# A change to a kernel

A Trainium2 kernel in raw Bass. Each change is traced through the code before it is run; then its result is given, and at the end why.

## The inputs

From the reference program:

~~~python
kernel_name = 'mk_hybrid_d2_jaxref_r8_3f3c28'
~~~

The reference program's inputs, by name, type and shape:

~~~text
L0_attn_a_x: float32 [4, 1024, 128]
L0_attn_a_W_in: float32 [128, 128]
L0_attn_a_b_in: float32 [128]
L0_attn_a_log_A: float32 [16, 8]
L0_attn_a_B_p: float32 [16, 8]
L0_attn_a_C_p: float32 [16, 8]
L0_attn_a_W_out: float32 [128, 128]
L0_attn_a_b_out: float32 [128]
L0_attn_a_gamma: float32 [128]
L0_attn_a_beta: float32 [128]
L0_attn_b_Wq: float32 [128, 128]
L0_attn_b_bq: float32 [128]
L0_attn_b_Wk: float32 [128, 128]
L0_attn_b_bk: float32 [128]
L0_attn_b_Wv: float32 [128, 128]
L0_attn_b_bv: float32 [128]
L0_ffn_gate: float32 [128, 8]
L0_ffn_experts_w1: float32 [8, 128, 512]
L0_ffn_experts_w2: float32 [8, 512, 128]
L0_ffn_experts_w3: float32 [8, 128, 512]
L1_attn_a_Wq: float32 [128, 128]
L1_attn_a_bq: float32 [128]
L1_attn_a_Wk: float32 [128, 128]
L1_attn_a_bk: float32 [128]
L1_attn_a_Wv: float32 [128, 128]
L1_attn_a_bv: float32 [128]
L1_attn_a_Wp: float32 [128, 128]
L1_attn_a_bp: float32 [128]
L1_attn_a_rel_bias_table: float32 [32, 16]
L1_attn_b_w_qkv: float32 [128, 3072]
L1_attn_b_w_out: float32 [1024, 128]
L1_attn_b_ln_g: float32 [128]
L1_attn_b_ln_b: float32 [128]
L1_attn_b_mem_beta: float32 [1, 16, 1, 1]
L1_ffn_w_router: float32 [128, 4]
L1_ffn_w_v: float32 [4, 128, 1024]
L1_ffn_w_proj: float32 [4, 512, 128]
~~~

## The kernel

This version passes the check below. Parts that the changes do not touch are left out, as marked.

~~~python
from contextlib import ExitStack
import concourse.bass as bass
from concourse import mybir
F32 = mybir.dt.float32
U32 = mybir.dt.uint32
I32 = mybir.dt.int32
ALU = mybir.AluOpType
ACT = mybir.ActivationFunctionType
AX_X = mybir.AxisListType.X
P = 128
BATCH, SEQ = 4, 1024
NT = BATCH * SEQ // P
# ... lines 13 to 19 left out
    def sb(self, name, shape, dt=F32):
        return self.ctx.enter_context(self.nc.sbuf_tensor(f"{self.prefix}_{name}", shape, dt))
    def ps(self, name, shape, dt=F32):
# ... lines 23 to 43 left out
def bc(ap, k):
    return ap.unsqueeze(1).to_broadcast([ap.shape[0], k, ap.shape[1]])
def bl(ap, n):
    return ap.unsqueeze(2).to_broadcast([ap.shape[0], ap.shape[1], n])
# ... lines 48 to 79 left out
def ssm_layer(nc, g, x, w_in_t, b_in, log_a, b_p, c_p, w_out_t, b_out, gamma, beta):
    with ExitStack() as ctx:
# ... lines 82 to 93 left out
        so, ro, nbo = s.sb("so", [P, 2, CT]), s.sb("ro", [P, 2, CT]), s.sb("nbo", [P, 2, CT])
# ... lines 95 to 101 left out
        made, params_turned, params_ready, e_ready, setup = (s.sem(n) for n in ("made", "params_turned", "params_ready", "e_ready", "setup"))
# ... lines 103 to 110 left out
        with nc.Block() as block:
# ... lines 112 to 123 left out
            def _(pool):
# ... lines 125 to 133 left out
                for c in range(NC_ - 1):
                    u = c % 2
                    pool.wait_ge(z_ready, c + 1)
                    nc.gpsimd.tensor_tensor(zg[:, u], z[:, u], bc(rows[:, 0, :], CT), ALU.mult).then_inc(zg_ready, 1)
# ... lines 138 to 140 left out
                    nc.gpsimd.tensor_tensor(t[:, u], zg[:, u], bc(rows[:, 1, :], CT), ALU.add).then_inc(t_ready, 1)
# ... lines 142 to 211 left out
            def _(pe):
# ... lines 213 to 224 left out
                def output_bias(c):
                    if c >= 2:
                        pe.wait_ge(z_ready, c - 1)
                    nc.tensor.matmul(ps_o[c % 2][:], g.ones[0:1, :], bc(brow[:], CT),
                                     start=True, stop=False, skip_group_check=True)
                def output(c):
                    pe.wait_ge(y_ready, c + 1)
                    for k in range(CT):
                        last = nc.tensor.matmul(ps_o[c % 2][:, k, :], y[:, c % 2, k * P:k * P + P], woc[:], start=False, stop=True,
                                                skip_group_check=True)
# ... lines 235 to 256 left out
            def _(dve):
# ... lines 258 to 272 left out
                def constants():
# ... lines 274 to 281 left out
                    nc.vector.tensor_copy(decay[:], cols[:, 4:5].to_broadcast([P, CHUNK])).then_inc(setup, 1)
# ... lines 283 to 307 left out
                def gamma_and_beta(c):
# ... lines 309 to 311 left out
                    nc.vector.tensor_tensor(zg[:, c % 2], z[:, c % 2], bc(rows[:, 0, :], CT), ALU.mult).then_inc(zg_ready, 1)
                    dve.wait_ge(zg_ready, c + 1)
                    nc.vector.tensor_tensor(t[:, c % 2], zg[:, c % 2], bc(rows[:, 1, :], CT), ALU.add).then_inc(t_ready, 1)
# ... lines 315 to 351 left out
def expert_layer(nc, g, name, experts, top, weights, gate_w, up_of, down, result=None):
# ... lines 353 to 356 left out
    SLOTS = K + E - 1
# ... lines 358 to 362 left out
    with ExitStack() as ctx:
# ... lines 364 to 389 left out
        held, past_mid, tok, second, spare = (s.sb(n, [P, SLOTS]) for n in ("held", "past_mid", "tok", "second", "spare"))
# ... lines 391 to 401 left out
        ps = s.ps("ps", [P, 8, 512])
# ... lines 403 to 409 left out
        S = {n: s.sem(n) for n in names}
# ... lines 411 to 422 left out
        with nc.Block() as block:
# ... lines 424 to 469 left out
                pool.sem_inc(S["made"], 1)
# ... lines 471 to 560 left out
            def _(pe):
# ... lines 562 to 612 left out
                def up(n, first, bank):
                    for j in range(IB):
                        last = nc.tensor.matmul(ps[:, bank, j * P:j * P + P], up_w[:, n % WS, first + j * P:first + j * P + P], xst[:, n % 2, :], start=True, stop=True)
# ... lines 616 to 644 left out
            def _(dve):
# ... lines 646 to 656 left out
                for b in range(2):
                    dve.wait_ge(S["lg_turned"], b + 1)
                    half = slice(b * (NT // 2), b * (NT // 2) + NT // 2)
                    for r in range(top):
                        here = lg[:, half] if r else ps_l[:, half]
                        if r:
                            ch.link(nc.vector.scalar_tensor_tensor(lg[:, half], hot[:, 0, half], -3.0e38, ps_l[:, half], ALU.mult, ALU.add))
                        ch.link(nc.vector.tensor_reduce(best[:, r, half], here, AX_X, ALU.max))
                        ch.link(nc.vector.tensor_tensor(is_best[:, half], here, bl(best[:, r, half], E), ALU.is_equal))
                        ch.link(nc.vector.tensor_tensor(is_best[:, half], is_best[:, half], bc(countdown[:], NT // 2), ALU.mult))
                        ch.link(nc.vector.tensor_reduce(first[:, half], is_best[:, half], AX_X, ALU.max))
                        ch.link(nc.vector.tensor_tensor(hot[:, r, half], bc(countdown[:], NT // 2), bl(first[:, half], E), ALU.is_equal))
# ... lines 669 to 699 left out
                ch.link(nc.vector.tensor_tensor(past[:], bl(slot_id[0:1, :], E), bc(done[0:1], SLOTS), ALU.is_ge))
# ... lines 701 to 711 left out
                ch.link(nc.vector.scalar_tensor_tensor(tok[:], held[:], float(MID), past_mid[:], ALU.add, ALU.add))
                nc.vector.tensor_copy(token_at[:], tok[:]).then_inc(S["table_ready"], 1)
                ch.link(nc.vector.scalar_tensor_tensor(spare[:], held[:], 0.0, spare_row[:], ALU.is_equal, ALU.mult))
                if top == 2:
                    ch.link(nc.vector.tensor_scalar(second[:], codes[:, 1], 0.0, float(TOKENS), ALU.not_equal, ALU.mult))
                    ch.link(nc.vector.tensor_tensor(tok[:], tok[:], second[:], ALU.add))
                nc.vector.tensor_tensor(result_at[:], tok[:], spare[:], ALU.add).then_inc(S["place_ready"], 1)
# ... lines 719 to 768 left out
def landmark_layer(nc, g, wq, bq, wk, bk, wv, bv):
# ... lines 770 to 775 left out
    with ExitStack() as ctx:
# ... lines 777 to 792 left out
        loaded, made, spread = (s.sem(n) for n in ("loaded", "made", "spread"))
# ... lines 794 to 802 left out
        with nc.Block() as block:
# ... lines 804 to 864 left out
            def _(pe):
# ... lines 866 to 879 left out
                def sum_tile(n):
                    b, t = n // TB, n % TB
                    bank = ps_sum[:, b % 2, :]
# ... lines 883 to 886 left out
                    nc.tensor.matmul(bank[:, 0:P], kk[:, n % 4, :], k3[:, n % 4, :], start=(t == 0), stop=(t == TB - 1), skip_group_check=True)
                    nc.tensor.matmul(bank[0:LM, P:2 * P], avg[:, WIN - PER * t:WIN - PER * t + LM], kk[:, n % 4, :],
                                     start=False, stop=(t == TB - 1), skip_group_check=True)
# ... lines 890 to 1017 left out
def causal_layer(nc, g, wq, bq, wk, bk, wv, bv, wp, bp, table, wq_sw, bq_sw, wk_sw, bk_sw, rope, onehot):
    H, D = 16, 8
    TB = SEQ // P
    NP = 3
    KD = NP * NP * D
# ... lines 1023 to 1026 left out
    SCALE = 1.0 / D ** 0.5
# ... lines 1028 to 1049 left out
    def halves_of(b):
        return [slice(0, CHUNK), slice(CHUNK, SEQ)] if b == 0 else [slice(0, SEQ)]
# ... lines 1052 to 1138 left out
    with ExitStack() as ctx:
# ... lines 1140 to 1157 left out
        vp = s.sb("vp", [P, 2, TB, H, D + 1])
# ... lines 1159 to 1171 left out
        ps = s.ps("ps", [P, 8, 512])
        dram_bias = nc.dram_tensor("scratch_bias", (H, 384), F32).ap()
        dram_toeplitz = nc.dram_tensor("scratch_toeplitz", (H, P, W2), F32).ap()
        dram_pieces = [nc.dram_tensor("scratch_q_piece", (2, NP, D, 2, H, CHUNK), BF).ap(), nc.dram_tensor("scratch_k_piece", (2, D, NP, H, SEQ), BF).ap()]
# ... lines 1176 to 1206 left out
        with nc.Block() as block:
            @block.sync
            def _(sp):
# ... lines 1210 to 1233 left out
                def stack(u):
# ... lines 1235 to 1239 left out
                    heads = slice(gr * G4, gr * G4 + G4)
                    q_rows = dram_pieces[0][b % 2].rearrange("a d c h t -> (a d) c h t")[:, :, heads]
                    k_rows = dram_pieces[1][b % 2].rearrange("d c h t -> (d c) h t")[:, heads]
                    for c in range(2):
                        sp.dma_start(queries[0:KD, u % 3, c], q_rows[:, c].unsqueeze(1).to_broadcast([NP * D, NP, G4, CHUNK])).then_inc(stacks_loaded[u % 3], 16)
                    for a in range(NP):
                        sp.dma_start(stacks[a * NP * D:(a + 1) * NP * D, u % 3, 1], k_rows).then_inc(stacks_loaded[u % 3], 16)
# ... lines 1247 to 1259 left out
            def _(pool):
# ... lines 1261 to 1268 left out
                nc.gpsimd.memset(vp[:, :, :, :, D:D + 1], 1.0).then_inc(filled, 1)
# ... lines 1270 to 1289 left out
                for b in range(BATCH):
# ... lines 1291 to 1298 left out
                    nc.gpsimd.tensor_tensor(xb, xb, bc(bias_row[:], TB), ALU.add).then_inc(x_biased, 1)
# ... lines 1300 to 1303 left out
            def _(act):
                nc.scalar.activation(norm_std[:], g.MV[:, :, 1], ACT.Sqrt, bias=g.eps[:, 0:1]).then_inc(std_ready, 1)
                def turn_bias(gr, n):
                    heads = slice(gr * G4 // 2, gr * G4 // 2 + G4 // 2)
# ... lines 1308 to 1330 left out
                def values(b, n):
                    act.wait_ge(slot_filled, n + 1)
                    nc.scalar.activation(vp[:, b % 2, :, :, 0:D], slot(n).rearrange("p a (t h d) -> p (a t) h d", t=CT, d=D), ACT.Copy).then_inc(vp_ready, 1)
                    act.wait_ge(vp_ready, b + 1)
                    act.sem_inc(slot_free[n % 2], 1)
                def scores(u, bi, j0):
                    lo, mid, hi = span(*blocks[bi])
                    c0 = blocks[bi][0] * CHUNK
                    for j in range(j0, j0 + 2):
# ... lines 1340 to 1348 left out
                        nc.scalar.activation(pt[:, i % 8, lo - c0:hi - c0], ps[:, tile_bank(i), lo - c0:hi - c0], ACT.Exp, scale=SCALE).then_inc(p_ready, 1)
# ... lines 1350 to 1362 left out
            def _(pe):
# ... lines 1364 to 1420 left out
                def scores(u, bi, j0):
# ... lines 1422 to 1431 left out
                    for j in range(j0, j0 + 2):
# ... lines 1433 to 1435 left out
                        last = nc.tensor.matmul(ps[:, tile_bank(i), lo - c0:hi - c0], stacks[:, u % 3, 1, j, kt * P:kt * P + P], queries[:, u % 3, q4, j, lo - c0:hi - c0],
                                                start=True, stop=(lo == mid or by_vector(bi, j)), skip_group_check=True)
                        if lo < mid and not by_vector(bi, j):
                            for k in range(NP):
                                last = nc.tensor.matmul(ps[:, tile_bank(i), lo - c0:mid - c0], ident_bf[:], bias_kp[:, k, (u % NG * G4 + j) // 2, lo - kt * P:mid - kt * P],
                                                        start=False, stop=(k == NP - 1), skip_group_check=True)
                        last.then_inc(st_ready, 1)
                def products(u, bi):
# ... lines 1444 to 1452 left out
                    for j in range(G4):
                        i = u * NS + bi * G4 + j
                        pe.wait_ge(p_ready, i + 1)
                        nc.tensor.matmul(ps[32 * j:32 * j + D + 1, 7, lo - c0:hi - c0], vp[:, b % 2, kt, gr * G4 + j, :], pt[:, i % 8, lo - c0:hi - c0],
                                         start=(kt == 0), stop=(kt == 4 * q4 + 3), skip_group_check=True).then_inc(pv_done, 1)
# ... lines 1458 to 1480 left out
            def _(dve):
# ... lines 1482 to 1486 left out
                def turn_x(b, n):
                    if b == 0:
# ... lines 1489 to 1498 left out
                        nc.vector.tensor_copy(bv_wide[:], bv_col.to_broadcast([P, P])).then_inc(bv_spread, 1)
# ... lines 1500 to 1533 left out
                def turn_bias(gr, n):
                    heads = slice(gr * G4 // 2, gr * G4 // 2 + G4 // 2)
# ... lines 1536 to 1561 left out
                    lo, mid, _ = span(q4, kt)
                    c0 = q4 * CHUNK
                    if by_vector(bi, j0 + 1):
                        i = u * NS + bi * G4 + j0 + 1
                        dve.wait_ge(st_ready, i + 1)
                        tile = ps[:, tile_bank(i), lo - c0:mid - c0]
                        nc.vector.tensor_tensor(tile, tile, bias_kd[:, (u % NG * G4 + j0) // 2, lo - kt * P:mid - kt * P], ALU.add).then_inc(bias_added, 1)
                def join(u, hf):
                    if u:
                        dve.wait_ge(mp_ready, 2 * u + hf - 1)
                    cols = slice(hf * HALF, hf * HALF + HALF)
                    nc.vector.tensor_tensor(m_all[:, cols], m_near[:, u % 2, cols], m_far[:, u % 2, cols], ALU.max).then_inc(m_ready, 1)
                def lower(u, hf, n):
                    dve.wait_ge(slot_filled, n + 1)
                    if u or hf:
                        dve.wait_ge(mp_loaded, (2 * u + hf) * 16 * NP)
                    turned = slot_row(n)[0:HALF, 0:P]
                    ch.link(nc.vector.tensor_scalar(m_piece[:, 0, :], turned, -1.0, None, ALU.mult))
                    ch.mark(nc.vector.scalar_tensor_tensor(m_rest[:], turned, -1.0, m_piece[:, 0, :], ALU.mult, ALU.subtract))
                    ch.wait()
                    dve.sem_inc(slot_free[n % 2], 1)
                    ch.link(nc.vector.tensor_copy(m_piece[:, 1, :], m_rest[:]))
                    nc.vector.tensor_tensor(m_piece[:, 2, :], m_rest[:], m_piece[:, 1, :], ALU.subtract).then_inc(mp_ready, 1)
                def gather_y(u, n):
                    b, gr = u // NG, u % NG
                    dve.wait_ge(slot_filled, n + 1)
                    if gr == 0 and b:
                        dve.wait_ge(oT_ready, b)
                    turned = slot_row(n).rearrange("p (t j d) -> p t j d", t=TB, j=G4)
                    ch.link(nc.vector.reciprocal(yrs[:], turned[:, :, :, D]))
                    nc.vector.tensor_tensor(yy[:, :, gr * G4 * D:gr * G4 * D + G4 * D].rearrange("p t (j d) -> p t j d", d=D),
                                            turned[:, :, :, 0:D], yrs[:].unsqueeze(3).to_broadcast([P, TB, G4, D]), ALU.mult).then_inc(yy_ready, 1)
                    dve.wait_ge(yy_ready, u + 1)
                    dve.sem_inc(slot_free[n % 2], 1)
                def out(b, n):
                    dve.wait_ge(slot_filled, n + 1)
                    dve.wait_ge(x_biased, b + 1)
                    xb = g.X[:, b * TB:b * TB + TB, :]
                    nc.vector.tensor_tensor(xb, slot_row(n).rearrange("p (t d) -> p t d", t=TB), xb, ALU.add).then_inc(x_added, 1)
                    dve.wait_ge(x_added, b + 1)
                    dve.sem_inc(slot_free[n % 2], 1)
                    if b == BATCH - 1:
                        for k in range(TB + 1):
                            row_stats(b, k)
                def row_stats(b, k):
                    if k < TB:
                        nc.vector.bn_stats(raw[:, k, :], g.X[:, b * TB + k, :]).then_inc(stats_made, 1)
                    if 1 <= k <= TB:
                        dve.wait_ge(stats_made, b * TB + k)
                        nc.vector.bn_aggr(g.MV[:, b * TB + k - 1, :], raw[:, k - 1, :])
                walk(turn_x=turn_x, project=project, split=split, top=top, values=values, turn_bias=turn_bias, join=join, lower=lower, scores=scores, gather_y=gather_y, out=out, row_stats=row_stats)
        s.clear()
def memory_layer(nc, g, wq, wk, wv, w_out, ln_g, ln_b, mem_beta, rope):
    H, D, SEG = 16, 64, 32
    W = SEQ // SEG
    QH = 4
    NQ = H // QH
    PB = QH // 2
    SCALE = D ** -0.5
    E1 = D + 1
    SC = 2 * PB * E1
    UP, OT = 4, 192
    N = W * NQ
    LEARNED = N - NQ
    GROUP = 4 * NQ
    with ExitStack() as ctx:
        s = Scope(nc, ctx, "im")
        norm = Norm(nc, g, s)
        w2 = s.sb("w2", [P, 2, H // 2, P])
        wv_s = s.sb("wv", [P, H * D])
        wo = s.sb("wo", [P, H // 2, P])
        lncol = s.sb("lncol", [P, 2])
        cs = s.sb("cs", [P, 2, SEG])
        mask = s.sb("mask", [P, PB, SEG])
        gate = s.sb("gate", [P, 3, H])
        xn = s.sb("xn2", [P, 2, CT, P])
        XT = s.sb("xt_all", [P, W, BATCH * SEG])
        ee, rr, below = s.sb("ee", [P, 4 * P]), s.sb("rr", [P, 4 * P]), s.sb("below", [P, 4 * P])
# ... lines 1640 to 1645 stand in the diff
        uu = s.sb("uu", [P, 2, QH, E1])
        rd, dn = s.sb("rd", [P, QH]), s.sb("dn", [P, QH])
        s1 = s.sb("s1", [P, QH, SEG])
        pe_, pn, pt = s.sb("pe_", [P, QH, SEG]), s.sb("pn", [P, QH, SEG]), s.sb("pt", [P, QH, SEG])
        pt_e = s.sb("pt_e", [P, 2, QH, BATCH, SEG])
        own, share, own_g = s.sb("own", [P, BATCH, SEG]), s.sb("share", [P, H]), s.sb("own_g", [P, NQ, QH, BATCH, SEG])
        nm, sm, rs = s.sb("nm", [P, QH]), s.sb("sm", [P, 2, QH]), s.sb("rs", [P, QH])
        m1 = s.sb("m1", [P, 2, QH, D])
        oT = s.sb("ot", [P, 2, H // 2, BATCH, 4, SEG])
        raw = s.sb("raw", [P, BATCH, 6])
        ps = s.ps("ps", [P, 8, 512])
        b_qk, b_lift = ps[:, 2, :], ps[:, 3, :]
        b_up = ps[:, UP:UP + BATCH, 0:PB * E1]
# ... lines 1659 to 1669 stand in the diff
        def pairs(ap):
            return ap.rearrange("p (e k) d -> p e k d", e=2)
        def over(ap, n):
            return ap.rearrange("p (e k) -> p e k", e=2).unsqueeze(3).to_broadcast([P, 2, PB, n])
# ... lines 1674 to 1680 stand in the diff
        products, added_in, stats_in = {}, {}, {}
        for p, (i, first) in enumerate(parts):
            for b in range(BATCH):
                slot = GROUP * (i + 1) + 4 + (2 * first + b) // (1 if i < W // 4 - 2 else 2)
                if i == W // 4 - 1:
                    slot = N + 1 + first // PB
                products.setdefault(slot, []).append((p, b))
            added_in[slot + 1] = p
            if p % NQ == NQ - 1 and i < W // 4 - 1:
                for b in range(BATCH):
                    stats_in[slot + 2 + b] = (i, b)
        adds_by = [sum(at <= k for at in added_in) for k in range(N + 7)]
        def idle(*_):
            pass
        with nc.Block() as block:
            @block.sync
            def _(sp):
                sp.dma_start(lncol[:, 0:1], ln_g.rearrange("(p a) -> p a", a=1)).then_inc(S["rows_loaded"], 16)
                sp.dma_start(lncol[:, 1:2], ln_b.rearrange("(p a) -> p a", a=1)).then_inc(S["rows_loaded"], 16)
                sp.dma_start(gate[:, 0, :], mem_beta.rearrange("a h b c -> (a h b c)").partition_broadcast(P)).then_inc(S["gate_loaded"], 16)
                for i, m in enumerate((wq, wk)):
                    sp.dma_start(w2[:, i], m.rearrange("d (n f) -> d n f", f=P)).then_inc(S["loaded"], 16)
# ... lines 1703 to 1720 stand in the diff
                for b in range(BATCH):
                    pool.wait_ge(S["made"], b + 1)
                    nc.gpsimd.affine_select(out=mask[32 * b:32 * b + 32], in_=mask[32 * b:32 * b + 32], compare_op=ALU.is_ge, fill=-1.0e30,
                                            base=0, pattern=[[0, PB], [-1, SEG]], channel_multiplier=1).then_inc(S["made"], 1)
                pool.wait_ge(S["made"], 5)
                nc.gpsimd.memset(mem[:], 0.0).then_inc(S["made"], 1)
                pool.wait_ge(S["made"], 6)
                nc.gpsimd.memset(mem[:, :, :, :, D:E1], 1.0e-6).then_inc(S["made"], 1)
                pool.wait_ge(S["made"], 7)
                nc.gpsimd.memset(uu[:, :, :, D:E1], -1.0).then_inc(S["made"], 1)
                pool.wait_ge(S["made"], 8)
                nc.gpsimd.memset(own[:], 0.0).then_inc(S["made"], 1)
                for b in range(BATCH):
                    pool.wait_ge(S["made"], 9 + b)
                    nc.gpsimd.memset(own[SEG * b:SEG * b + SEG, b, :], 1.0).then_inc(S["made"], 1)
                pool.wait_ge(S["made"], 13)
                nc.gpsimd.memset(mem_by[:], 0.0).then_inc(S["made"], 1)
                pool.wait_ge(S["made"], 14)
# ... lines 1739 to 1744 stand in the diff
                        shape = [P, PB, BATCH, SEG]
                        gated = nc.gpsimd.tensor_tensor(own_g[:, q, e * PB:e * PB + PB], own[:].unsqueeze(1).to_broadcast(shape),
                                                        share[:, q * QH + e:q * QH + QH:2].unsqueeze(2).unsqueeze(3).to_broadcast(shape), ALU.mult)
                gated.then_inc(S["own_gated"], 1)
                pool.wait_ge(S["own_gated"], 1)
                def spread(j):
                    pool.wait_ge(S["pt_ready"], j + 1)
                    if j >= 2:
                        pool.wait_ge(S["weighed"], j - 1)
                    shape = [P, QH, BATCH, SEG]
                    nc.gpsimd.tensor_tensor(pt_e[:, j % 2], pt[:].unsqueeze(2).to_broadcast(shape), own_g[:, j % NQ], ALU.mult).then_inc(S["pte_ready"], 1)
                def surprise(j):
                    pool.wait_ge(S["pn_ready"], j + 1)
                    pool.wait_ge(S["known"], j + 1)
                    pool.wait_ge(S["lifted"], j + 1)
                    new = uu[:, j % 2, :, 0:D]
                    nc.gpsimd.tensor_tensor(new, new, values_of(j), ALU.subtract).then_inc(S["u_ready"], 1)
# ... lines 1762 to 1767 stand in the diff
                def features(k):
                    pool.wait_ge(S["below_exp"], k + 1)
                    if k >= 3:
                        pool.wait_ge(S["recalled"], k - 2)
                    nc.gpsimd.tensor_tensor(el[:, k % 3].rearrange("p a b -> p (a b)"), ee[:], rr[:], ALU.add).then_inc(S["el_ready"], 1)
                for k in range(N + 3):
                    if k < N:
                        features(k)
                    if 0 <= k - 3 < LEARNED:
                        surprise(k - 3)
                    if 0 <= k - 3 < N:
                        spread(k - 3)
                    if k < N:
                        rotate(k)
            @block.scalar
            def _(act):
                norm.act_std(act)
                act.wait_ge(S["rows_loaded"], 32)
                for c in range(2 * BATCH):
                    b, h = c // 2, c % 2
                    act.wait_ge(S["turned"], c + 1)
                    nc.scalar.activation(XT[:, h * 16:h * 16 + 16, b * SEG:b * SEG + SEG], ps[:, 2 + c % 2, :].rearrange("p (w t) -> p w t", t=SEG), ACT.Identity,
                                         scale=lncol[:, 0:1], bias=lncol[:, 1:2]).then_inc(S["xt_ready"], 1)
                act.wait_ge(S["gate_loaded"], 16)
                nc.scalar.activation(gate[:, 1, :], gate[:, 0, :], ACT.Exp, scale=-1.0)
                nc.scalar.activation(gate[:, 2, :], gate[:, 0, :], ACT.Exp).then_inc(S["g_ready"], 1)
                def copy_out(j):
                    act.wait_ge(S["weighed"], j + 1)
                    w, q = j // NQ, j % NQ
                    if j >= 2 * GROUP and j % GROUP == 0:
                        act.wait_ge(S["out_ready"], 4 * NQ * (j // GROUP - 1))
                    nc.scalar.activation(oT[:, w // 4 % 2, q * PB:q * PB + PB, :, w % 4, :], b_ot.rearrange("p n (b t) -> p n b t", t=SEG), ACT.Copy).then_inc(S["ot_copied"], 1)
                def features(k):
                    act.wait_ge(S["proj_ready"], k + 1)
                    if k:
                        act.wait_ge(S["el_ready"], k)
                    nc.scalar.activation(below[:], b_qk, ACT.Relu, scale=-1.0).then_inc(S["below_ready"], 1)
                    nc.scalar.activation(rr[:], b_qk, ACT.Relu).then_inc(S["er_ready"], 1)
                    act.wait_ge(S["below_ready"], k + 1)
                    nc.scalar.activation(ee[:], below[:], ACT.Exp, scale=-1.0).then_inc(S["below_exp"], 1)
                def recall(j):
                    act.wait_ge(S["nm_ready"], j + 1)
                    if j:
                        act.wait_ge(S["pn_ready"], j)
                    for h in range(QH):
                        last = nc.scalar.activation(pe_[:, h, :], s1[:, h, :], ACT.Exp, bias=nm[:, h:h + 1], accum_out=sm[:, j % 2, h:h + 1])
                    last.then_inc(S["p_ready"], 1)
                def lift_out(k):
                    act.wait_ge(S["lift_ready"], k + 1)
                    if k >= NQ:
                        act.wait_ge(S["weighed"], k - NQ + 1)
                    nc.scalar.activation(lift[:, k % NQ].rearrange("p a b -> p (a b)"), b_lift, ACT.Copy).then_inc(S["lifted"], 1)
                for k in range(-1, N + 5):
                    if 0 <= k - 4 < N:
                        copy_out(k - 4)
                    if 0 <= k < N:
                        lift_out(k)
                    if k + 1 < N:
                        features(k + 1)
                    if 0 <= k - 2 < N:
                        recall(k - 2)
            @block.tensor
            def _(pe):
                def for_heads(fn):
                    for blk in range(PB):
                        for b in range(BATCH):
                            for parity in range(2):
                                last = fn(slice(D * parity, D * parity + D), parity, blk, b, slice(SEG * b, SEG * b + SEG))
                    return last
                def for_pairs(fn):
                    for blk in range(PB):
                        for b in range(BATCH):
                            last = fn(blk, b, slice(SEG * b, SEG * b + SEG))
# ... lines 1841 to 1851 stand in the diff
                        pe.wait_ge(S["mem_ready"], min(j + 1, LEARNED))
                    if j:
                        pe.wait_ge(S["ot_copied"], j)
                    pe.wait_ge(S["pte_ready"], j + 1)
                    for n in range(PB):
                        nc.tensor.transpose(ps[:, UP + n, OT:OT + P], m1[:, j % 2, 2 * n:2 * n + 2, :].rearrange("p h d -> p (h d)"), g.ident[:])
                    for n in range(PB):
                        for e in range(2):
                            last = nc.tensor.matmul(ps[D * e:D * e + D, UP + n, OT:OT + P], values_of(j)[:, 2 * n + e, :], pt_e[:, j % 2, PB * e + n].rearrange("p b t -> p (b t)"),
                                                    start=False, stop=True, skip_group_check=True)
# ... lines 1862 to 1867 stand in the diff
                                                                   start=True, stop=True, skip_group_check=True))
                def num(j):
                    q, r = j % NQ, j % 3
                    for_pairs(lambda blk, b, tok: nc.tensor.matmul(ps[tok, 1, blk * 2 * E1:blk * 2 * E1 + 2 * E1], el[:, r, blk, tok], mem_by[:, q, :, b, blk, :],
                                                                   start=True, stop=True, skip_group_check=True)).then_inc(S["recalled"], 1)
                def lift_values(k):
                    q = k % NQ
                    if k:
                        pe.wait_ge(S["lifted"], k)
                    nc.tensor.matmul(b_lift[:, 0:QH * D], XT[:, k // NQ, :], wv_s[:, q * QH * D:(q + 1) * QH * D], start=True, stop=True)
                def project(k):
                    q = k % NQ
                    if k:
                        pe.wait_ge(S["ab_used"], k)
                        pe.wait_ge(S["er_ready"], k)
                    x = XT[:, k // NQ, :]
                    for i in range(2):
                        for n in range(PB):
                            c = (i * PB + n) * P
                            last = nc.tensor.matmul(b_qk[:, c:c + P], w2[:, i, q * PB + n, :], x, start=True, stop=True)
                    last.then_inc(S["proj_ready"], 1)
                def product(k, p, b):
                    i, first = parts[p]
                    pe.wait_ge(S["ot_copied"], GROUP * i + 3 * NQ + first // PB + 1)
                    pe.wait_ge(S["mem_ready"], min(k - 3, LEARNED))
                    if p:
                        pe.wait_ge(S["x_ready"], p)
                    for f in range(first, first + PB):
                        last = nc.tensor.matmul(b_out[:, b // 2, b % 2, :], oT[:, i % 2, f, b].rearrange("p s t -> p (s t)"), wo[:, f, :], start=(f == first), stop=(f == first + PB - 1))
                    last.then_inc(S["out_ready"], 1)
                def learn(j):
                    r = j % 2
                    pe.wait_ge(S["u_ready"], j + 1)
                    pe.wait_ge(S["lifted"], j + 1)
                    if j:
                        pe.wait_ge(S["mem_ready"], j)
                        pe.wait_ge(S["ot_copied"], j)
                    if adds_by[j + 3]:
                        pe.wait_ge(S["x_ready"], adds_by[j + 3])
                    keys = lift[:, j % NQ, 1].rearrange("p (n f) -> p n f", f=P)
                    for blk in range(PB):
                        for parity in range(2):
                            half = slice(D * parity, D * parity + D)
                            for b in range(BATCH):
                                tok = slice(SEG * b, SEG * b + SEG)
                                last = nc.tensor.matmul(b_up[half, b, blk * E1:blk * E1 + E1], keys[tok, blk, half], uu[tok, r, 2 * blk + parity, :],
                                                        start=True, stop=True, skip_group_check=True)
                    last.then_inc(S["upd_ready"], 1)
                def lift_keys(k):
                    pe.wait_ge(S["el_ready"], k + 1)
                    for n in range(PB):
                        last = nc.tensor.transpose(b_lift[:, QH * D + n * P:QH * D + n * P + P], el[:, k % 3, PB + n, :], g.ident[:])
                    last.then_inc(S["lift_ready"], 1)
                for c in range(2 * BATCH):
                    pe.wait_ge(S["xn_ready"], c + 1)
                    if c >= 2:
                        pe.wait_ge(S["xt_ready"], c - 1)
                    for n in range(CT):
                        last = nc.tensor.transpose(ps[:, 2 + c % 2, n * P:n * P + P], xn[:, c % 2, n, :], g.ident[:])
# ... lines 1927 to 1938 stand in the diff
                        weigh(k - 4)
                    if 0 <= k < N:
                        lift_keys(k)
                    if k + 1 < N:
                        project(k + 1)
                    for p, b in products.get(k, ()):
                        product(k, p, b)
                    if 0 <= k - 3 < LEARNED:
                        learn(k - 3)
            @block.vector
            def _(dve):
                norm.dve_rstd(dve)
                for c in range(2 * BATCH):
                    if c >= 2:
                        dve.wait_ge(S["turned"], c - 1)
                    for n in range(CT):
                        t = c * CT + n
                        last = nc.vector.tensor_scalar(xn[:, c % 2, n, :], g.X[:, t, :], g.MV[:, t, 0:1], norm.RS[:, t:t + 1], ALU.subtract, ALU.mult)
                    last.then_inc(S["xn_ready"], 1)
                dve.wait_ge(S["g_ready"], 1)
                dve.wait_ge(S["made"], 16)
                nc.vector.tensor_scalar_add(gate[:, 1:3, :], gate[:, 1:3, :], 1.0).then_inc(S["setup"], 1)
                dve.wait_ge(S["setup"], 1)
                nc.vector.reciprocal(share[:], gate[:, 2, :]).then_inc(S["share_ready"], 1)
                dve.wait_ge(S["loaded"], 80)
                seg = lambda ap: ap.rearrange("p (n t) -> p n t", t=SEG)
                tab = lambda i: bc(cs[:, i, :], 4 * P // SEG)
                def remember(j):
                    dve.wait_ge(S["upd_ready"], j + 1)
                    m = mem[:, j % NQ].rearrange("p b k e -> p b (k e)")
                    nc.vector.tensor_tensor(m, m, b_up, ALU.subtract).then_inc(S["mem_ready"], 1)
                def sines(k):
                    dve.wait_ge(S["er_ready"], k + 1)
                    if k >= 2:
                        dve.wait_ge(mates_ready[k % 2], 32 * (k // 2))
                    nc.vector.tensor_tensor(seg(t2[:, k % 2, :]), seg(b_qk), tab(1), ALU.mult).then_inc(S["t2_ready"], 1)
                def cosines(k):
                    if k:
                        dve.wait_ge(S["rope_ready"], k)
                    nc.vector.tensor_tensor(seg(t1[:]), seg(b_qk), tab(0), ALU.mult).then_inc(S["ab_used"], 1)
                def shares(j):
                    dve.wait_ge(S["p_ready"], j + 1)
                    nc.vector.reciprocal(rs[:], sm[:, j % 2]).then_inc(S["rsum_ready"], 1)
                def scale_p(j):
                    dve.wait_ge(S["rsum_ready"], j + 1)
                    nc.vector.tensor_tensor(pn[:], pe_[:], bl(rs[:], SEG), ALU.mult).then_inc(S["pn_ready"], 1)
                def turn_p(j):
                    dve.wait_ge(S["pn_ready"], j + 1)
                    if j:
                        dve.wait_ge(S["pte_ready"], j)
# ... lines 1989 to 1996 stand in the diff
                    nc.vector.tensor_reduce(nm[:], s1[:], AX_X, ALU.max, negate=True).then_inc(S["nm_ready"], 1)
                    dve.wait_ge(S["rd_ready"], j + 1)
                    nc.vector.scalar_tensor_tensor(dn[:], num_view[:, :, D], 1.0e-6, gate[:, 1, q * QH:q * QH + QH], ALU.add, ALU.mult).then_inc(S["den_ready"], 1)
                    if 2 <= j < LEARNED:
                        dve.wait_ge(S["upd_ready"], j - 1)
                    nc.vector.tensor_tensor(uu[:, r, :, 0:D], prev_view[:, :, 0:D], bl(rd[:], D), ALU.mult).then_inc(S["known"], 1)
                    dve.wait_ge(S["den_ready"], j + 1)
                    nc.vector.reciprocal(dn[:], dn[:]).then_inc(S["dn_ready"], 1)
                    dve.wait_ge(S["dn_ready"], j + 1)
                    if j >= 2:
                        dve.wait_ge(S["weighed"], j - 1)
                    nc.vector.tensor_tensor(m1[:, r], num_view[:, :, 0:D], bl(dn[:], D), ALU.mult).then_inc(S["m1_ready"], 1)
                def add(p):
                    tile = parts[p][0]
                    dve.wait_ge(S["out_ready"], BATCH * (p + 1))
                    if p:
                        dve.wait_ge(S["x_ready"], p)
                    rows = g.X[:, tile:NT:SEQ // P, :].rearrange("p (c d) f -> p c d f", c=2)
                    nc.vector.tensor_tensor(rows, rows, b_out, ALU.add).then_inc(S["x_ready"], 1)
                def row_stats(i, b):
                    dve.wait_ge(S["x_ready"], NQ * (i + 1))
                    nc.vector.bn_stats(raw[:, b, :], g.X[:, i + b * (SEQ // P), :]).then_inc(S["stats"], 1)
                def row_sums(i, b):
                    dve.wait_ge(S["stats"], BATCH * i + b + 1)
                    nc.vector.bn_aggr(g.MV[:, i + b * (SEQ // P), :], raw[:, b, :])
                for k in range(N + 6):
                    if 0 <= k - 4 < LEARNED:
                        remember(k - 4)
                    if k < N:
                        sines(k)
                    if k < N:
                        cosines(k)
                    if 0 <= k - 3 < N:
                        shares(k - 3)
                    if 0 <= k - 3 < N:
                        scale_p(k - 3)
                        turn_p(k - 3)
                    if k in added_in:
                        add(added_in[k])
                    if k - 1 in stats_in:
                        row_sums(*stats_in[k - 1])
                    if k in stats_in:
                        row_stats(*stats_in[k])
                    if 0 <= k - 2 < N:
                        recall(k - 2)
                for b in range(BATCH):
                    row_stats(W // 4 - 1, b)
                for b in range(BATCH):
                    row_sums(W // 4 - 1, b)
        s.clear()
class Globals:
    pass
def build(nc, a, out):
    with ExitStack() as ctx:
        s = Scope(nc, ctx, "g")
        g = Globals()
        g.X = s.sb("x", [P, NT, P])
        g.MV, g.mv4 = s.sb("mv", [P, NT, 2]), s.sb("mv4", [P, CT, 2])
        g.ident, g.ones = s.sb("ident", [P, P]), s.sb("ones", [P, P])
        g.eps, g.iota8 = s.sb("eps", [P, 1]), s.sb("iota8", [P, 8])
        g.stored = s.sem("stored")
        E0, E1 = a["L0_ffn_gate"].shape[1], a["L1_ffn_w_router"].shape[1]
        first_weights, later_weights = ctx.enter_context(ExitStack()), ctx.enter_context(ExitStack())
        s0 = Scope(nc, first_weights, "w0")
        w13, w2 = s0.sb("w13", [P, E0, 1024]), s0.sb("w2", [P, E0, 4, P])
        gate = s0.sb("gate", [P, E0])
        g.weights_loaded = s.sem("weights_loaded")
        def load_weights(sp):
            for dst, src in ((gate[:], a["L0_ffn_gate"]), (w13[:, :, 0:512], a["L0_ffn_experts_w1"].rearrange("e h i -> h e i")),
                             (w13[:, :, 512:1024], a["L0_ffn_experts_w3"].rearrange("e h i -> h e i")),
                             (w2[:], a["L0_ffn_experts_w2"].rearrange("e (b i) h -> i e b h", i=P))):
                sp.dma_start(dst, src).then_inc(g.weights_loaded, 16)
        g.load_weights = load_weights
        later = {}
        def place_later_weights():
            s1 = Scope(nc, later_weights, "w1")
            wv, wp, router = (s1.sb(n, sh) for n, sh in (("wv", [P, E1, 1024]), ("wproj", [P, E1, 4, P]), ("router", [P, E1])))
# ... lines 2074 to 2101 left out
def shape_constants():
    import math
    import numpy as np
    T, D = 1024, 8
    inv = (1.0 / 10000.0 ** (np.arange(0, D, 2, dtype=np.float32) / D)).astype(np.float32)
# ... lines 2107 to 2154 left out
~~~

## The check

Each version is built for the chip and then run in the instruction-level simulator with its race detector on. The run must end, and the outputs must be finite and agree with the reference within bounds. A version can fail by a data race, a semaphore race, a deadlock, NaN or inf, wrong values, a read of memory that it has not written, or a refusal by the build. The simulator fills memory that was never written with NaN and refuses most reads of bytes that still belong to an earlier tile. The race detector takes semaphore waits and drains, with what follows from them, as order. Queue order serves between TensorE's matmuls and transposes, except in the row-tile case below; on another engine it does not order a compute instruction's write after an earlier compute instruction's read, whatever the distance. It also counts as data races, when nothing orders them, two engines on one PSUM bank and 32-partition quadrant, reads included; two matmuls from different row tiles of one tiling mode into one bank and quadrant; and two Pool instructions in which different Q7 cores both read or both write the same 16 partitions, the cores being counted from each operand's start partition. A wait on an engine's compute instruction covers its earlier compute instructions. Most reads of SBUF or PSUM bytes last written under another tensor's name are refused, padding included.

## Change 1, to the kernel above

~~~diff
--- before.py
+++ after.py
@@ -1640,6 +1640,7 @@
         t1, t2, mates = s.sb("t1", [P, 4 * P]), s.sb("t2", [P, 2, 4 * P]), s.sb("mates", [P, 2, 4 * P])
         rope_qk = s.sb("rope_qk", [P, 2, 2 * PB, P])
         el = s.sb("el", [P, 3, 2 * PB, P])
+        keys_by = s.sb("keys_by", [P, 2, 2, PB, P])
         mem = s.sb("mem", [P, NQ, BATCH, PB, E1])
         mem_by = s.sb("mem_by", [P, NQ, 2, BATCH, PB, E1])
         lift = s.sb("lift", [P, NQ, 2, QH * D])
@@ -1659,11 +1660,12 @@
         b_ot = ps[:, UP:UP + PB, OT:OT + P]
         b_out = ps[:, UP + 2:UP + 4, OT:OT + 2 * P].rearrange("p c (d f) -> p c d f", f=P)
         names = ("rows_loaded", "gate_loaded", "loaded", "made", "g_ready", "setup", "xn_ready", "turned", "xt_ready", "proj_ready", "t2_ready", "mates_even", "mates_odd",
-                 "ab_used", "below_ready", "er_ready", "below_exp", "el_ready", "rope_ready", "lift_ready", "lifted", "scored", "recalled", "s1_ready", "rd_ready", "nm_ready",
+                 "ab_used", "below_ready", "er_ready", "below_exp", "el_ready", "rope_ready", "keys_even", "keys_odd", "lift_ready", "lifted", "scored", "recalled", "s1_ready", "rd_ready", "nm_ready",
                  "known", "u_ready", "den_ready", "dn_ready", "m1_ready", "p_ready", "share_ready", "own_gated", "rsum_ready", "pn_ready", "pt_ready", "pte_ready",
                  "upd_ready", "mem_ready", "placed_a", "placed_b", "placed_c", "placed_d", "weighed", "ot_copied", "out_ready", "x_ready", "stats")
         S = {n: s.sem(n) for n in names}
         mates_ready = (S["mates_even"], S["mates_odd"])
+        keys_placed = (S["keys_even"], S["keys_odd"])
         placed = (S["placed_a"], S["placed_b"], S["placed_c"], S["placed_d"])
         def both_banks(first, width):
             return ps[:, 0:2, first:first + width]
@@ -1674,7 +1676,7 @@
         def sorted_heads(ap):
             return ap.rearrange("p (k e) d -> p e k d", e=2)
         prev_view, num_view = (ps[:, bank, 0:QH * E1].rearrange("p (h d) -> p h d", d=E1) for bank in range(2))
-        score_view = both_banks(SC, PB * SEG)
+        score_view = ps[:, 0, SC:SC + 2 * PB * SEG].rearrange("p (k e t) -> p e k t", k=PB, e=2)
         def values_of(j):
             return lift[:, j % NQ, 0].rearrange("p (h d) -> p h d", h=QH)
         parts = [(i, PB * q) for i in range(W // 4) for q in range(NQ)]
@@ -1703,18 +1705,28 @@
                 sp.dma_start(cs[:], rope).then_inc(S["loaded"], 16)
                 sp.dma_start(wv_s[:], wv).then_inc(S["loaded"], 16)
                 sp.dma_start(wo[:], w_out.rearrange("(n f) d -> f n d", f=P)).then_inc(S["loaded"], 16)
+                def place_keys(k):
+                    sp.wait_ge(S["rope_ready"], k + 1)
+                    if k >= 2:
+                        sp.wait_ge(S["scored"], k - 1)
+                    for e in range(2):
+                        half = slice(D * e, D * e + D)
+                        sp.dma_start(keys_by[half, k % 2, e], rope_qk[half, k % 2, PB:2 * PB]).then_inc(keys_placed[k % 2], 16)
                 for k in range(N):
                     sp.wait_ge(S["t2_ready"], k + 1)
                     if k >= 2:
                         sp.wait_ge(S["rope_ready"], k - 1)
                     for odd in range(2):
                         sp.dma_start(mates[1 - odd:P:2, k % 2, :], t2[odd:P:2, k % 2, :]).then_inc(mates_ready[k % 2], 16)
+                    if k:
+                        place_keys(k - 1)
                     if 0 <= k - 4 < N - NQ:
                         j = k - 4
                         sp.wait_ge(S["mem_ready"], j + 1)
                         for e in range(2):
                             half = slice(D * e, D * e + D)
                             sp.dma_start(mem_by[half, j % NQ, e], mem[half, j % NQ]).then_inc(placed[j % NQ], 16)
+                place_keys(N - 1)
             @block.gpsimd
             def _(pool):
                 nc.gpsimd.memset(mask[:], 0.0).then_inc(S["made"], 1)
@@ -1739,6 +1751,8 @@
                 for e in range(2):
                     nc.gpsimd.memset(mem_by[D * e:D * e + D, :, e, :, :, D:E1], 1.0e-6).then_inc(S["made"], 1)
                 pool.wait_ge(S["made"], 16)
+                nc.gpsimd.memset(keys_by[:], 0.0).then_inc(S["made"], 1)
+                pool.wait_ge(S["made"], 17)
                 pool.wait_ge(S["share_ready"], 1)
                 for q in range(NQ):
                     for e in range(2):
@@ -1762,6 +1776,7 @@
                 def rotate(k):
                     if k >= 2:
                         pool.wait_ge(S["scored"], k - 1)
+                        pool.wait_ge(keys_placed[k % 2], 32 * (k // 2))
                     pool.wait_ge(S["ab_used"], k + 1)
                     pool.wait_ge(mates_ready[k % 2], 32 * (k // 2 + 1))
                     nc.gpsimd.tensor_tensor(rope_qk[:, k % 2].rearrange("p a b -> p (a b)"), t1[:], mates[:, k % 2, :], ALU.subtract).then_inc(S["rope_ready"], 1)
@@ -1841,11 +1856,9 @@
                     return last
                 def score(j):
                     r = j % 2
-                    pe.wait_ge(S["rope_ready"], j + 1)
-                    if j:
-                        pe.wait_ge(S["m1_ready"], j)
-                    for_heads(lambda half, bank, blk, b, tok: nc.tensor.matmul(ps[tok, bank, SC + blk * SEG:SC + blk * SEG + SEG], rope_qk[half, r, blk, tok], rope_qk[half, r, PB + blk, tok],
-                                                                               start=True, stop=True, skip_group_check=True)).then_inc(S["scored"], 1)
+                    pe.wait_ge(keys_placed[r], 32 * (j // 2 + 1))
+                    for_pairs(lambda blk, b, tok: nc.tensor.matmul(ps[tok, 0, SC + blk * 2 * SEG:SC + blk * 2 * SEG + 2 * SEG], rope_qk[:, r, blk, tok], keys_by[:, r, :, blk, tok],
+                                                                   start=True, stop=True, skip_group_check=True)).then_inc(S["scored"], 1)
                 def weigh(j):
                     pe.wait_ge(S["m1_ready"], j + 1)
                     if LEARNED:
@@ -1862,6 +1875,8 @@
                     last.then_inc(S["weighed"], 1)
                 def prev(j):
                     q, r = j % NQ, j % 3
+                    if j:
+                        pe.wait_ge(S["m1_ready"], j)
                     if j >= NQ:
                         pe.wait_ge(placed[q], 32 * (j // NQ))
                     for_pairs(lambda blk, b, tok: nc.tensor.matmul(ps[tok, 0, blk * 2 * E1:blk * 2 * E1 + 2 * E1], el[:, r, PB + blk, tok], mem_by[:, q, :, b, blk, :],
@@ -1927,12 +1942,12 @@
                     last.then_inc(S["turned"], 1)
                 pe.wait_ge(S["xt_ready"], 2 * BATCH)
                 pe.wait_ge(S["loaded"], 80)
-                pe.wait_ge(S["made"], 16)
+                pe.wait_ge(S["made"], 17)
                 for k in range(-1, N + 5):
                     if 0 <= k - 2 < N:
-                        score(k - 2)
                         prev(k - 2)
                         num(k - 2)
+                        score(k - 2)
                     if 0 <= k < N:
                         lift_values(k)
                     if 0 <= k - 4 < N:
@@ -1989,8 +2004,8 @@
                     nc.vector.transpose(pt[:].rearrange("p a b -> p (a b)"), pn[:].rearrange("p a b -> p (a b)")).then_inc(S["pt_ready"], 1)
                 def recall(j):
                     q, r = j % NQ, j % 2
-                    dve.wait_ge(S["recalled"], j + 1)
-                    nc.vector.scalar_tensor_tensor(s1[:].rearrange("p (e k) t -> p e (k t)", e=2), score_view, SCALE, bc(mask[:].rearrange("p k t -> p (k t)"), 2),
+                    dve.wait_ge(S["scored"], j + 1)
+                    nc.vector.scalar_tensor_tensor(s1[:].rearrange("p (e k) t -> p e k t", e=2), score_view, SCALE, mask[:].unsqueeze(1).to_broadcast([P, 2, PB, SEG]),
                                                    ALU.mult, ALU.add).then_inc(S["s1_ready"], 1)
                     nc.vector.reciprocal(rd[:], prev_view[:, :, D]).then_inc(S["rd_ready"], 1)
                     dve.wait_ge(S["s1_ready"], j + 1)
~~~

### Trace

1. The diff, hunk by hunk.
 - New SBUF tile `keys_by` [P,2,2,PB,P], 4096 bytes per partition.
 - New semaphores `keys_even` and `keys_odd`, grouped as `keys_placed`.
 - `score_view` moves from banks 0 and 1 to bank 0 alone, ordered (k e t).
 - SP gains `place_keys`, called inside the loop and once after it.
 - Pool gains a memset of `keys_by`; `made` now reaches 17.
 - `rotate` gains a wait on `keys_placed`.
 - `score` becomes full-height matmuls; it loses its `rope_ready` and `m1_ready` waits.
 - `prev` gains the `m1_ready` wait.
 - PE startup waits for `made` 17; PE order becomes prev, num, score.
 - DVE `recall` waits on `scored`, and its `s1` operands have three free dims.

2. Shapes and columns. PB=2, E1=65, SC=2·2·65=260. The score for blk 0 writes columns 260:324 and blk 1 writes 324:388, inside the 512-column bank. The moving operand `keys_by[:, r, :, blk, tok]` is [128,2,32], so 64 columns in (e,t) order. `score_view` reads 260:388 as (k e t): k step 64, e step 32. It is presented as e,k,t and matches s1's `"p (e k) t"`. prev uses columns 0:260, so nothing overlaps.

3. Do the products equal the old ones? `keys_by[half, k % 2, e]` receives `rope_qk[half, k % 2, PB:2 * PB]` only for `half = slice(D * e, D * e + D)`. The other 64 partitions of each e stay zero from the memset. A contraction over all 128 partitions against `rope_qk[:, r, blk, tok]` therefore gives, for e=0, the head on partitions 0:64 plus zeros, and for e=1 the other head. The other query half is finite, since `rotate` writes the whole slot. The values agree.

4. Who writes `keys_by` first? The memset runs on Pool after `made` 16, and Pool then waits for 17 before `rotate(0)`. `place_keys(0)` waits `rope_ready` 1, so its DMAs follow the memset. PE waits `made` 17 and then `keys_placed`. No unwritten read remains. DVE still waits `made` 16, which Pool reaches before the memset, so `share_ready` is not blocked.

5. Semaphore counts. Each k adds 2×16 to `keys_placed[k%2]`. `score(0)` waits even 32, `score(1)` odd 32, `score(2)` even 64; the last, j=N-1=127, waits odd 32·64=2048, and odd k number 64. Can slot k's DMAs fill a count meant for k-2? For k=2, SP waits `scored` 1, which follows `score(0)`, which waited for the full 32. The Trainium skill's DMA page says only the full increment of all in-flight transfers means landed; here the two transfers are awaited together, and the next pair begins after that wait. The Pool wait `32 * (k // 2)` at k=2 is 32 and cannot be met by k=2's own DMAs, which need `rotate(2)`. Closed.

6. Is `rope_qk` overwritten while in use? `rotate(k)` waits `scored` k-1, which is `score(k-2)`, and the completed DMAs of k-2. Both readers are covered. `score` reads the query half after `keys_placed`, whose DMAs were issued after SP saw `rope_ready` j+1, so the removed wait is carried along.

7. Overwriting `keys_by`: `place_keys(k)` waits `scored` k-1, the reader of the same slot. Closed.

8. PSUM banks 0 and 1. The collision rule needs DVE reads kept apart from PE writes per bank and quadrant. `prev(j)` waits `m1_ready` j; m1 is the last DVE read in `recall(j-1)`, after the s1, rd, dn and uu reads. num and score follow on PE in order. `recall(j)` waits `scored` j+1, now the last of the three, hence covering prev and num. Start flags clear bits only and nothing accumulates. Every matmul of the three has K=128, so no two row tiles meet in a bank. Closed.

9. Other users of `recalled`: `features(k)` on Pool frees `el[k%3]` by `recalled` k-2, which is num(k-3); prev precedes it. The mem_by overwrite follows `mem_ready`, through learn, `u_ready`, `known` and `recall`, which now waits on `scored`, issued after num. Closed.

10. Deadlock? SP trip k issues mates(k), then place_keys(k-1), waiting `rope_ready` k and `scored` k-2.
 - rotate(k-1) needs mates(k-1) (SP trip k-1), `ab_used` k (DVE trip k-1), keys k-3 (SP trip k-2) and `scored` k-2 (PE trip k-1).
 - score(k-3) in PE trip k-1 needs keys k-3, placed in SP trip k-2.
 - - First trips: k=0 skips; k=1 place_keys(0) needs rotate(0), which needs mates(0) and `ab_used` 1.
 - Middle, k=10: place_keys(9) needs rotate(9) and score(7); score(7) needs keys 7 from SP trip 8 and `m1_ready` 7 from recall(6).
 - Pool's surprise and spread ahead of rotate(k-1) need index k-4, which rests on DVE trip k-1.
 - Last: place_keys(127) after the loop needs rotate(127) and `scored` 126; score(127) comes in PE trip 129.
 No wait points forward to a later SP trip. mem_by's placement for j=k-4 serves prev(k) in PE trip k+2. No cycle.

11. Space. In this layer oT 32768, mem_by 16640, XT 16384 and the rest come to roughly 147 KiB, g.X adds 16 KiB, and the new tile 4 KiB. The later expert weights' residency is left out, so no total can be formed; growth is small.

12. Operand legality. The DMA sides are SBUF with partitions in dim 0 and [64,2,128] on both sides. DVE takes one PSUM tensor, `score_view`, with `mask` in SBUF. Does `scalar_tensor_tensor` accept three free dims? s1 merges to one and mask to two, but `score_view` (e 32, k 64, t 1) cannot merge. The Trainium skill says only that the three-pattern 3-D tensor_tensor layout has no immediate; this instruction carries `SCALE`. Its own layout is not stated, and the other printed uses need at most two free dims. This stays an open risk of a refusal.

13. Weighing. Order, counts, zeros, banks and columns close. The riskiest new access is `score` reading `keys_by`, closed by `pe.wait_ge(keys_placed[r], 32 * (j // 2 + 1))` together with the memset ahead of `rotate`. The only unresolved point is the three-dim operand of `scalar_tensor_tensor`, which would show as a build refusal. The forecast is a pass, with that as the main doubt.

Verdict before the run: it passes the check (chance of passing: 69 in 100).

### Result

The version was refused by the build.

~~~text
AssertionError: scalar_tensor_tensor: in0 lowers to [[4096, 128], [32, 2], [64, 2], [1, 32]], which has 3 free dimensions of more than one element; the compiler back end takes at most two besides the partition dimension (contiguous dimensions merge: slice or rearrange the operand so that they do, or issue one scalar_tensor_tensor per outer index) (the compiler back end: "ScalarTensorTensor instruction requires 2D or 3D inputs")
  line 2108, in <lambda>: lambda: memory_layer(nc, g, a["wq"], a["wk"], a["wv"], *(a["L1_attn_b_" + n] for n in ("w_out", "ln_g", "ln_b", "mem_beta")), a["rope_b"]),
  line 1963, in memory_layer: @block.vector
  line 2056, in _: recall(k - 2)
  line 2008, in recall: nc.vector.scalar_tensor_tensor(s1[:].rearrange("p (e k) t -> p e k t", e=2), score_view, SCALE, mask[:].unsqueeze(1).to_broadcast([P, 2, PB, SEG]),
~~~

## Trying a fix

Step 12 left this open: the message's `[32, 2], [64, 2], [1, 32]` are e, k and t of `score_view`, after partition entry `[4096, 128]`. Neither pair merges, and two free dims are allowed. One instruction per e can supply the cure, leaving `score` and its columns alone.

~~~diff
--- before.py
+++ after.py
@@ -2006,6 +2006,7 @@
                     q, r = j % NQ, j % 2
                     dve.wait_ge(S["scored"], j + 1)
-                    nc.vector.scalar_tensor_tensor(s1[:].rearrange("p (e k) t -> p e k t", e=2), score_view, SCALE, mask[:].unsqueeze(1).to_broadcast([P, 2, PB, SEG]),
-                                                   ALU.mult, ALU.add).then_inc(S["s1_ready"], 1)
+                    for e in range(2):
+                        last = nc.vector.scalar_tensor_tensor(s1[:, e * PB:e * PB + PB, :], score_view[:, e], SCALE, mask[:], ALU.mult, ALU.add)
+                    last.then_inc(S["s1_ready"], 1)
                     nc.vector.reciprocal(rd[:], prev_view[:, :, D]).then_inc(S["rd_ready"], 1)
                     dve.wait_ge(S["s1_ready"], j + 1)
~~~

For each e, `score_view[:, e]` has k step 64 and t step 1, two free dims; `s1` and `mask` slices are contiguous. Only the second instruction raises `s1_ready`, so its count stays j + 1 and the wait covers the first. The build had passed the PE block before stopping in DVE, so an unseen refusal is unlikely. The doubt left is a race or wrong value in the key placement, never yet run; its waits recount cleanly. Chance of passing: 90 in 100.

The patched version passed the check.

The run confirms that one instruction per e is accepted and that the waits, which had not run before, pass the check; the patched version was not run on a chip. The patch cures the fault. It gives up the single `scalar_tensor_tensor` that writes `s1` in `recall` for two, and keeps bank 0 and the full-height matmuls. The columns that `score` writes, ordered e, k, t, are another place to mend.

## Why change 1 failed

The deciding rule comes from the build's message: a `scalar_tensor_tensor` operand may keep at most two free dimensions of more than one element once contiguous ones have merged. Before the change `both_banks(SC, PB * SEG)` protected these lines: within each bank k and t were contiguous, so the operand had one dimension for the bank and one for the columns.

On a chip. The build refuses this version, so no program exists and nothing reaches a chip.

The trace in hindsight. Step 12 reached the exact operand: "`score_view` (e 32, k 64, t 1) cannot merge". It then left the instruction's limit as an open risk, and step 13 forecast a pass on that basis. The limit itself is printed only in the later message. The removed lines were a strong sign: the passing `recall` took `score_view` as `both_banks(SC, PB * SEG)`, `s1` through `"p (e k) t -> p e (k t)"` and the mask through `bc(...)`, each with at most two free dimensions, and the change gave that form up for this one instruction. Step 12 observed that other printed uses need at most two free dimensions, but took from it only an open risk and did not weigh it against the pass.

Step 12 also cited a layout of `tensor_tensor` without an immediate for an instruction that carries `SCALE`; it decides nothing here.

Step 10's middle trips hold: `place_keys(9)` waits `scored` 8, which is `score(7)`, issued in PE trip 9 after `m1_ready` 7 from `recall(6)`. The patched version keeps these waits and passed.

To carry over. When a change alters the shape or layout of a `scalar_tensor_tensor` operand, write out its [step, count] pairs, merge the contiguous ones, and count what is left: more than two free dimensions of more than one element are refused by the build.
